# A change to a kernel

A Trainium2 kernel in Tile for eight cores. Each change is traced through the code before it is run; then its result is given, and at the end why.

## The inputs

From the reference program:

~~~python
kernel_name = 'mk_macaron_d1_jaxref_r8_64c3c9'
_drawn_inputs = setup_float32
def setup_float32(seed: int=0):
    np.random.seed(seed)
    _w = jnp.asarray
    def _L0_attn_setup():
        import jax, jax.numpy as jnp
        import numpy as np
        import math
        DIM = 128
        HEADS = 16
        DIM_K = DIM // HEADS
        SEQ = 256
        def _rope_tables(seq_len, dim):
            pos = jnp.arange(seq_len, dtype=jnp.float32)[:, None]
            freqs = jnp.exp(jnp.arange(0, dim, 2, dtype=jnp.float32) * (-math.log(10000.0) / dim))
            ang = pos * freqs
            return (jnp.cos(ang), jnp.sin(ang))
        def _apply_rope(x, cos, sin):
            even = x[..., ::2]
            odd = x[..., 1::2]
            return jnp.concatenate([even * cos - odd * sin, even * sin + odd * cos], axis=-1)
        key = jax.random.key(0)
        ks = jax.random.split(key, 6)
        B, S, D = (2, SEQ, DIM)
        scale = 1.0 / math.sqrt(D)
        return {'x': jax.random.normal(ks[0], (B, S, D), dtype=jnp.float32), 'wq': jax.random.normal(ks[1], (D, D), dtype=jnp.float32) * scale, 'wk': jax.random.normal(ks[2], (D, D), dtype=jnp.float32) * scale, 'wv': jax.random.normal(ks[3], (D, D), dtype=jnp.float32) * scale, 'wo_w': jax.random.normal(ks[4], (D, D), dtype=jnp.float32) * scale, 'wo_b': jax.random.normal(ks[5], (D,), dtype=jnp.float32) * 0.01}
    _L0_attn_in = _L0_attn_setup()
    def _L0_ffn_setup():
        import jax, jax.numpy as jnp
        import numpy as np
        E = 16
        K = 4
        B, S, H, I = (4, 128, 128, 256)
        key = jax.random.key(0)
        k0, k1, k2, k3 = jax.random.split(key, 4)
        scale = 0.02
        return {'hidden_states': jax.random.normal(k0, (B, S, H), jnp.float32), 'router_w': jax.random.normal(k1, (H, E), jnp.float32) * scale, 'router_b': jnp.zeros((E,), jnp.float32), 'w1': jax.random.normal(k2, (E, H, I), jnp.float32) * scale, 'b1': jnp.zeros((E, I), jnp.float32), 'w2': jax.random.normal(k3, (E, I, H), jnp.float32) * scale, 'b2': jnp.zeros((E, H), jnp.float32)}
    _L0_ffn_in = _L0_ffn_setup()
    _d = {'L0_attn_x': _L0_attn_in['x'], 'L0_attn_wq': _L0_attn_in['wq'], 'L0_attn_wk': _L0_attn_in['wk'], 'L0_attn_wv': _L0_attn_in['wv'], 'L0_attn_wo_w': _L0_attn_in['wo_w'], 'L0_attn_wo_b': _L0_attn_in['wo_b'], 'L0_ffn_router_w': _L0_ffn_in['router_w'], 'L0_ffn_router_b': _L0_ffn_in['router_b'], 'L0_ffn_w1': _L0_ffn_in['w1'], 'L0_ffn_b1': _L0_ffn_in['b1'], 'L0_ffn_w2': _L0_ffn_in['w2'], 'L0_ffn_b2': _L0_ffn_in['b2']}
    _x0 = _d['L0_attn_x']
    _d['L0_attn_x'] = jax.random.normal(jax.random.fold_in(jax.random.key(0), 1), (1, 2048, 128), dtype=_x0.dtype)
    del _x0
    return _d
def setup_float32(seed=0):
    import zlib
    import numpy as np
    out = dict(_drawn_inputs(seed))
    spreads = {'L0_ffn_router_b': (0.0, 0.1), 'L0_ffn_b1': (0.0, 0.8), 'L0_ffn_b2': (0.0, 0.1)}
    factors = {'L0_attn_wo_b': 4.698, 'L0_ffn_w1': 2.998, 'L0_ffn_w2': 2.694}
    for name, (base, spread) in spreads.items():
        noise = np.random.default_rng([zlib.crc32(name.encode()), seed]).standard_normal(out[name].shape)
        drawn = base * np.exp(spread * noise) if base else spread * noise
        out[name] = jnp.asarray(drawn.astype(out[name].dtype))
    for name, factor in factors.items():
        out[name] = (out[name] * factor).astype(out[name].dtype)
    return out
def setup_inputs():
    return {k: jnp.asarray(v).astype(jnp.bfloat16) for k, v in setup_float32(0).items()}
~~~

## The kernel

This version passes the check below.

~~~python
import math
import numpy as np
import concourse.bass as bass
from concourse import mybir
BF = mybir.dt.bfloat16
F32 = mybir.dt.float32
U32 = mybir.dt.uint32
ALU = mybir.AluOpType
ACTF = mybir.ActivationFunctionType
AX = mybir.AxisListType
E, I, H = 16, 256, 128
NH, DK = 16, 8
KC = 128 + NH * 9
GROUPS = [list(range(8))]
def input_shard_spec():
    return {"L0_attn_x": (None, ("core_a", "core_b", "hbm"), None)}
def _rope_table():
    pos = np.arange(2048, dtype=np.float32)[:, None]
    freqs = np.exp(np.arange(0, 128, 2, dtype=np.float32) * (-math.log(10000.0) / 128)).astype(np.float32)
    ang = (pos * freqs).astype(np.float32)
    cos, sin = np.cos(ang), np.sin(ang)
    out = np.zeros((8, 128, 2, 256), np.float32)
    for r in range(8):
        for t in range(2):
            rows = r * 256 + 2 * np.arange(128) + t
            for half in range(2):
                out[r, half * 64:(half + 1) * 64, 0, t * 128:(t + 1) * 128] = cos[rows].T
                out[r, half * 64:(half + 1) * 64, 1, t * 128:(t + 1) * 128] = sin[rows].T
    return out.reshape(8, 128, 512)
def _consts():
    ident = np.eye(128, dtype=np.float32)
    mask = np.zeros((128, 4), np.float32)
    mask[np.arange(128), (np.arange(128) // 8) % 4] = 1.0
    iota = np.tile(np.arange(16, dtype=np.uint32), (128, 4)).view(np.float32)
    return np.concatenate([ident, mask, iota], axis=1)
def kernel(tc, ins, outs):
    nc = tc.nc
    x_in = ins["L0_attn_x"]
    rope_dram = nc.inline_tensor(_rope_table(), name="rope_tab")
    const_dram = nc.inline_tensor(_consts(), name="const_tab")
    from contextlib import ExitStack
    with ExitStack() as ctx:
        P = ctx.enter_context(tc.sbuf_pool(name="persist", bufs=1))
        W = ctx.enter_context(tc.sbuf_pool(name="work", bufs=2))
        HB = ctx.enter_context(tc.sbuf_pool(name="hid", bufs=6))
        SM = ctx.enter_context(tc.sbuf_pool(name="small", bufs=4))
        PB = ctx.enter_context(tc.sbuf_pool(name="probs", bufs=4))
        PSP = ctx.enter_context(tc.psum_pool(name="ps", bufs=1))
        count = [0]
        def bank(b, shape, nm, dt=F32):
            count[0] += 1
            return PSP.tile(shape, dt, name=f"{nm}_{count[0]}", offset=2048 * b)
        x_bf = P.tile([128, 2, H], BF, name="x_bf")
        cst = P.tile([128, 196], F32, name="cst")
        ident = cst[:, 0:128]
        maskj = cst[:, 128:132]
        iota4 = cst[:, 132:196].bitcast(U32).rearrange("p (j e) -> p j e", j=4)
        b1p = P.tile([128, I], BF, name="b1p")
        ind = [P.tile([128, 4, 128], BF, name=f"ind{u}") for u in range(4)]
        warm = P.tile([128, 512], BF, name="warm")
        econ = P.tile([128, 3], F32, name="econ")
        nhalf = P.tile([128, 1], F32, name="nhalf")
        w1 = [P.tile([128, 4, I], BF, name=f"w1_{j}") for j in range(4)]
        w2 = [P.tile([128, 4, I], BF, name=f"w2_{j}") for j in range(4)]
        rw = P.tile([128, E], BF, name="rw")
        rwf = P.tile([128, E], F32, name="rwf")
        identb = P.tile([128, 128], BF, name="identb")
        maskT = P.tile([128, 4, 128], BF, name="maskT")
        rb = P.tile([128, E], BF, name="rb")
        b2r = P.tile([16, H], BF, name="b2r")
        wraw = P.tile([128, 4, 128], BF, name="wraw")
        wob = P.tile([128, H], BF, name="wob")
        rope = P.tile([128, 2, 256], F32, name="rope")
        nc.vector.memset(warm[:], 0.0)
        nc.vector.memset(b1p[:], 0.0)
        nc.gpsimd.memset(nhalf[:], -0.5)
        nc.gpsimd.memset(econ[:], math.e)
        def load_w1(j, eng):
            eng.dma_start(out=w1[j][:], in_=ins["L0_ffn_w1"][4 * j:4 * j + 4, :, :].rearrange("e h i -> h e i"))
        def load_w2(j, eng):
            eng.dma_start(out=w2[j][:], in_=ins["L0_ffn_w2"][4 * j:4 * j + 4, :, :].rearrange("e (p c) h -> p e (c h)", c=2))
        def row(ap, n):
            return ap.rearrange("(o e) -> o e", o=1).broadcast_to([128, n])
        pid = nc.partition_id()
        nc.sync.dma_start(out=x_bf[:], in_=x_in[0, :, :].rearrange("(p t) h -> p t h", t=2))
        nc.scalar.dma_start(out=cst[:], in_=const_dram[:, :])
        load_w1(0, nc.sync)
        nc.scalar.dma_start(out=b1p[0:16, :], in_=ins["L0_ffn_b1"][:, :])
        nc.sync.dma_start(out=rw[:], in_=ins["L0_ffn_router_w"][:, :])
        nc.sync.dma_start(out=rb[:], in_=row(ins["L0_ffn_router_b"][:], E))
        nc.scalar.preload_act_table(ACTF.Gelu)
        load_w1(1, nc.sync)
        load_w2(0, nc.sync)
        nc.sync.dma_start(out=b2r[:], in_=ins["L0_ffn_b2"][:, :])
        load_w1(2, nc.sync)
        load_w2(1, nc.sync)
        load_w1(3, nc.sync)
        load_w2(2, nc.sync)
        load_w2(3, nc.sync)
        for u in range(4):
            nc.scalar.copy(out=ind[u][:], in_=ident[:, 4 * u:4 * u + 4].unsqueeze(2).broadcast_to([128, 4, 128]))
            if u == 1:
                nc.scalar.copy(out=rwf[:], in_=rw[:])
        nc.scalar.copy(out=identb[:], in_=ident)
        nc.scalar.copy(out=maskT[:], in_=maskj.unsqueeze(2).broadcast_to([128, 4, 128]))
        nc.sync.dma_start(out=wraw[:, 0, :], in_=ins["L0_attn_wq"][:, :])
        nc.sync.dma_start(out=wraw[:, 1, :], in_=ins["L0_attn_wk"][:, :])
        nc.sync.dma_start(out=wraw[:, 2, :], in_=ins["L0_attn_wv"][:, :])
        nc.sync.dma_start(out=wraw[:, 3, :], in_=ins["L0_attn_wo_w"][:, :])
        nc.sync.dma_start(out=rope[:].rearrange("p a b -> p (a b)"), in_=rope_dram[bass.ds(pid, 1), :, :].rearrange("o p f -> (o p) f"))
        nc.sync.dma_start(out=wob[:], in_=row(ins["L0_attn_wo_b"][:], H))
        pool_pid = nc.gpsimd.partition_id()
        pool_slot = [(pool_pid + (i + 1)) % 8 for i in range(7)]
        def warm_up(n, b):
            wps = bank(b, [128, 512], "wps")
            for _ in range(n):
                nc.tensor.matmul(wps[:], lhsT=warm[:, 0:128], rhs=warm[:], start=True, stop=True)
        warm_up(7, 7)
        def ln_stats(src):
            st = SM.tile([128, 6], F32, tag="st", name="st")
            nc.vector.bn_stats(out=st[:], in_=src)
            mv = SM.tile([128, 2], F32, tag="mv", name="mv")
            nc.vector.bn_aggr(out=mv[:], in_=st[:])
            rs = SM.tile([128, 1], F32, tag="rs", name="rs")
            ve = SM.tile([128, 1], F32, tag="ve", name="ve")
            nc.vector.tensor_scalar_add(ve[:], mv[:, 1:2], 1e-5)
            nc.gpsimd.tensor_tensor(out=rs[:], in0=ve[:], in1=nhalf[:], op=ALU.pow)
            return mv, rs
        def ln_apply(src, dst, mv, rs):
            nc.vector.tensor_scalar(out=dst, in0=src, scalar1=mv[:, 0:1], scalar2=rs[:], op0=ALU.subtract, op1=ALU.mult)
        class Moe:
            def __init__(self, t, xs, nm, ps, hps, pos, engs):
                self.t, self.xs, self.nm = t, xs, f"{nm}{t}"
                self.ps, self.hps, self.pos = ps, hps, pos
                self.xTf_copy, self.c_copy = engs
                self.hT, self.hp, self.po = {}, {}, {}
                self.xT = P.tile([128, H], BF, name=f"xT{self.nm}")
                self.acc = [P.tile([128, H], F32, name=f"acc{self.nm}_{k}") for k in range(3)]
            def pre(self):
                mv, rs = ln_stats(self.xs)
                yield
                xn = W.tile([128, H], F32, tag="xn", name="xn")
                ln_apply(self.xs, xn[:], mv, rs)
                ch = bank(self.ps, [128, 512], "ch")
                pt, pl, pc, pb = ch[:, 0:128], ch[:, 128:144], ch[0:16, 144:272], ch[:, 272:400]
                nc.tensor.transpose(out=pt, in_=xn[:], identity=ident)
                nc.vector.tensor_copy(out=self.xT[:], in_=pt)
                xTf = W.tile([128, H], F32, tag="xTf", name="xTf")
                self.xTf_copy(out=xTf[:], in_=pt)
                yield
                nc.tensor.matmul(pl, lhsT=xTf[:], rhs=rwf[:], start=True, stop=True)
                lg = SM.tile([128, E], F32, tag="lg", name="lg")
                nc.vector.tensor_tensor(out=lg[:], in0=pl, in1=rb[:], op=ALU.add)
                v8 = SM.tile([128, 8], F32, tag="v8", name="v8")
                nc.vector.max(out=v8[:], in_=lg[:])
                z = SM.tile([128, 3], F32, tag="z", name="z")
                nc.vector.tensor_tensor(out=z[:], in0=v8[:, 1:4], in1=v8[:, 0:1].broadcast_to([128, 3]), op=ALU.subtract)
                ez = P.tile([128, 4], F32, name=f"ez{self.nm}")
                nc.gpsimd.memset(ez[:, 0:1], 1.0)
                nc.gpsimd.tensor_tensor(out=ez[:, 1:4], in0=econ[:], in1=z[:], op=ALU.pow)
                i8 = SM.tile([128, 8], U32, tag="i8", name="i8")
                nc.vector.max_index(out=i8[:], in_max=v8[:], in_values=lg[:])
                eq = SM.tile([128, 4, E], F32, tag="eq", name="eq")
                nc.vector.tensor_tensor(out=eq[:], in0=iota4, in1=i8[:, 0:4].unsqueeze(2).broadcast_to([128, 4, E]), op=ALU.is_equal)
                ssum = SM.tile([128, 1], F32, tag="ssum", name="ssum")
                nc.vector.tensor_reduce(out=ssum[:], in_=ez[:], axis=AX.X, op=ALU.add)
                eqw = SM.tile([128, 4, E], F32, tag="eqw", name="eqw")
                nc.vector.tensor_tensor(out=eqw[:], in0=eq[:], in1=ez[:].unsqueeze(2).broadcast_to([128, 4, E]), op=ALU.mult)
                ri = SM.tile([128, 1], F32, tag="ri", name="ri")
                nc.vector.reciprocal(out=ri[:], in_=ssum[:])
                em = SM.tile([128, E], F32, tag="em", name="em")
                nc.vector.tensor_reduce(out=em[:], in_=eqw[:].rearrange("p j e -> p e j"), axis=AX.X, op=ALU.add)
                self.cw = P.tile([128, E], F32, name=f"cw{self.nm}")
                nc.vector.tensor_scalar(out=self.cw[:], in0=em[:], scalar1=ri[:], scalar2=0.5, op0=ALU.mult, op1=ALU.mult)
                yield
                nc.tensor.transpose(out=pc, in_=self.cw[:], identity=ident)
                cT = SM.tile([16, 128], BF, tag="cT", name="cT")
                self.c_copy(out=cT[:], in_=pc)
                yield
                nc.tensor.matmul(pb, lhsT=cT[:], rhs=b2r[:], start=True, stop=True)
                pbS = W.tile([128, H], F32, tag="pbS", name="pbS")
                self.c_copy(out=pbS[:], in_=pb)
                nc.gpsimd.tensor_tensor(out=self.acc[2][:], in0=pbS[:], in1=self.xs, op=ALU.add)
                yield
            def bias(self, u):
                hp = bank(self.hps[u], [128, 2, 4, 128], "hp")
                for c in range(2):
                    nc.tensor.matmul(hp[:, c, :, :], lhsT=b1p[:].rearrange("e (p c) -> e c p", c=2)[:, c, :],
                                     rhs=ind[u][:], start=True, stop=True, skip_group_check=True)
                self.hp[u] = hp
            def l1(self, u):
                if u not in self.hp:
                    self.bias(u)
                hp = self.hp.pop(u)
                for c in range(2):
                    for ee in range(4):
                        wt = w1[u][:, ee, :].rearrange("h (p c) -> h c p", c=2)
                        nc.tensor.matmul(hp[:, c, ee, :], lhsT=wt[:, c, :], rhs=self.xT[:], start=False, stop=True,
                                         skip_group_check=True)
                hT = HB.tile([128, 2, 4, 128], BF, tag="hT", name="hT")
                nc.scalar.activation(out=hT[:].rearrange("p c e n -> p (c e n)"), in_=hp[:].rearrange("p c e n -> p (c e n)"), func=ACTF.Gelu)
                self.hT[u] = hT
            def l2(self, u):
                hT = self.hT.pop(u)
                po = self.po[u] = bank(self.pos[u], [128, 4, H], "po")
                for ee in range(4):
                    for c in range(2):
                        nc.tensor.matmul(po[:, ee, :], lhsT=hT[:, c, ee, :], rhs=w2[u][:, ee, c * 128:(c + 1) * 128],
                                         start=(c == 0), stop=(c == 1))
            def add(self, u):
                po = self.po.pop(u)
                for ee in range(4):
                    e = 4 * u + ee
                    cw = self.cw[:, e:e + 1]
                    if ee == 3 and u < 3:
                        tmp = W.tile([128, H], F32, tag="tmp", name="tmp")
                        nc.scalar.activation(out=tmp[:], in_=po[:, ee, :], func=ACTF.Copy, scale=cw)
                        nc.gpsimd.tensor_tensor(out=self.acc[2][:], in0=self.acc[2][:], in1=tmp[:], op=ALU.add)
                        continue
                    acc = self.acc[ee % 2]
                    if u == 0 and ee < 2:
                        nc.vector.tensor_scalar(out=acc[:], in0=po[:, ee, :], scalar1=cw, scalar2=None, op0=ALU.mult)
                    else:
                        nc.vector.scalar_tensor_tensor(out=acc[:], in0=po[:, ee, :], scalar=cw, in1=acc[:],
                                                       op0=ALU.mult, op1=ALU.add)
                    if ee == 1 and u == 3:
                        nc.vector.tensor_tensor(out=acc[:], in0=acc[:], in1=self.acc[2][:], op=ALU.add)
            def final(self, dst):
                nc.vector.tensor_tensor(out=dst, in0=self.acc[0][:], in1=self.acc[1][:], op=ALU.add)
        def step(g, n=1):
            for _ in range(n):
                next(g, None)
        wT = P.tile([128, 6, 128], BF, name="wT")
        def prep_weights():
            pw = bank(7, [128, 4, 128], "pw", BF)
            for i in range(4):
                nc.tensor.transpose(out=pw[:, i, :], in_=wraw[:, i, :], identity=identb[:])
            yield
            for i in range(2):
                pt = pw[:, i, :].rearrange("p (e two) -> p two e", two=2)
                for half in range(2):
                    nc.scalar.copy(out=wT[:, 2 * i, 64 * half:64 * half + 64], in_=pt[:, half, :])
                nc.scalar.mul(wT[:, 2 * i + 1, 0:64], pt[:, 1, :], -1.0)
                nc.scalar.copy(out=wT[:, 2 * i + 1, 64:128], in_=pt[:, 0, :])
            nc.scalar.copy(out=wT[:, 4:6, :], in_=pw[:, 2:4, :])
        x1 = [P.tile([128, H], F32, name=f"x1_{t}") for t in range(2)]
        kv_own = [P.tile([128, KC], BF, name=f"kv_own{t}") for t in range(2)]
        kv_rem = [P.tile([128, 8, KC], BF, name=f"kv_rem{t}") for t in range(2)]
        kv_ord = [[P.tile([128, KC], BF, name=f"kv_ord{t}_{i}") for i in range(7)] for t in range(2)]
        qm = [P.tile([128, 4, 128], BF, name=f"qm{t}") for t in range(2)]
        for t in range(2):
            nc.gpsimd.memset(kv_own[t][:, 128:KC], 1.0)
        def heads(ap, d):
            return ap.rearrange("p (h d) -> p h d", h=NH)
        def qkv(t, cc):
            mv, rs = ln_stats(x1[t][:])
            xn = W.tile([128, H], BF, tag="xnb", name="xnb")
            ln_apply(x1[t][:], xn[:], mv, rs)
            ps = bank(6, [128, 2, 512], "qkvps")
            pt = ps[:, 0, 0:64].bitcast(BF)
            pk = ps[:, 0, 128:384].rearrange("p (a n) -> p a n", a=2)
            pv_ = ps[:, 0, 384:512]
            pq = ps[:, 1, 0:256].rearrange("p (a n) -> p a n", a=2)
            nc.tensor.transpose(out=pt, in_=xn[:], identity=identb[:])
            xT2 = W.tile([128, H], BF, tag="xT2", name="xT2")
            nc.vector.tensor_copy(out=xT2[:], in_=pt)
            yield
            for ab in range(2):
                nc.tensor.matmul(pk[:, ab, :], lhsT=wT[:, 2 + ab, :], rhs=xT2[:], start=True, stop=True)
            nc.tensor.matmul(pv_, lhsT=xT2[:], rhs=wT[:, 4, :], start=True, stop=True)
            for ab in range(2):
                nc.tensor.matmul(pq[:, ab, :], lhsT=wT[:, ab, :], rhs=xT2[:], start=True, stop=True)
            nc.scalar.copy(out=heads(kv_own[t][:, 128:KC], 9)[:, :, 0:8], in_=heads(pv_, 8))
            t1 = W.tile([128, 2, 128], F32, tag="t1", name="t1")
            nc.vector.tensor_tensor(out=t1[:], in0=pk, in1=rope[:, :, t * 128:(t + 1) * 128], op=ALU.mult)
            nc.vector.tensor_tensor(out=kv_own[t][:, 0:128], in0=t1[:, 0, :], in1=t1[:, 1, :], op=ALU.add)
            recv = cc.sems[t]
            inc = cc.remote_dma_broadcast_einops(kv_rem[t][:], kv_own[t][:], remote_sem=recv, repeat="R p f -> S p R f")
            cc.wait_inc(recv, inc, acquire=[kv_rem[t][:]])
            t2 = W.tile([128, 2, 128], F32, tag="t2", name="t2")
            nc.vector.tensor_tensor(out=t2[:], in0=pq, in1=rope[:, :, t * 128:(t + 1) * 128], op=ALU.mult)
            qT = W.tile([128, 128], BF, tag="qT", name="qT")
            nc.vector.tensor_tensor(out=qT[:], in0=t2[:, 0, :], in1=t2[:, 1, :], op=ALU.add)
            nc.vector.tensor_tensor(out=qm[t][:], in0=qT[:].unsqueeze(1).broadcast_to([128, 4, 128]), in1=maskT[:], op=ALU.mult)
            yield
        def reorder(t):
            for i in range(7):
                nc.gpsimd.tensor_copy(out=kv_ord[t][i][:], in_=kv_rem[t][:, bass.ds(pool_slot[i], 1), :].rearrange("p o f -> p (o f)"))
        scale = 1.0 / math.sqrt(DK)
        att = [P.tile([128, H], BF, name=f"att{t}") for t in range(2)]
        x2 = [P.tile([128, H], F32, name=f"x2_{t}") for t in range(2)]
        xw = [P.tile([128, H], F32, name=f"xw_{t}") for t in range(2)]
        class Attn:
            lag = []
            turn = 0
            def __init__(self, qt):
                self.qt = qt
                self.pv = bank(4 + qt, [128, NH, 9], "pv")
                self.n = 0
            def half(self, src):
                half, kT, vv = self.n % 2, src[:, 0:128], heads(src[:, 128:KC], 9)
                first, last = self.n == 0, self.n == 31
                self.n += 1
                sc = bank((0, 2, 6)[Attn.turn % 3], [128, 2, 4, 128], "sc")
                Attn.turn += 1
                for gg in range(2):
                    g = 2 * half + gg
                    nc.tensor.matmul(sc[:, gg, :, :], lhsT=kT[32 * g:32 * g + 32, :], rhs=qm[self.qt][32 * g:32 * g + 32, :, :], start=True, stop=True)
                pr = PB.tile([128, 8, 128], BF, tag="pr", name="pr")
                nc.scalar.activation(out=pr[:], in_=sc[:].rearrange("p a b c -> p (a b) c"), func=ACTF.Exp, scale=scale)
                def pv():
                    for hh in range(8):
                        h = 8 * half + hh
                        nc.tensor.matmul(self.pv[:, h, :], lhsT=pr[:, hh, :], rhs=vv[:, h, :], start=(first and hh == 0), stop=(last and hh == 7), skip_group_check=True)
                Attn.lag.append(pv)
                while len(Attn.lag) > 2:
                    Attn.lag.pop(0)()
            @staticmethod
            def drain():
                while Attn.lag:
                    Attn.lag.pop(0)()
        def post(qt, at):
            pv = at.pv
            rc = SM.tile([128, NH], F32, tag="rc", name="rc")
            nc.vector.reciprocal(out=rc[:], in_=pv[:, :, 8])
            nc.vector.tensor_tensor(out=heads(att[qt][:], 8), in0=pv[:, :, 0:8], in1=rc[:].unsqueeze(2).broadcast_to([128, NH, DK]), op=ALU.mult)
            yield
            ps = bank(4 + qt, [128, 512], "wops")
            pt, po = ps[:, 0:64].bitcast(BF), ps[:, 64:192]
            nc.tensor.transpose(out=pt, in_=att[qt][:], identity=identb[:])
            aT = W.tile([128, H], BF, tag="aT", name="aT")
            nc.vector.tensor_copy(out=aT[:], in_=pt)
            yield
            nc.tensor.matmul(po, lhsT=aT[:], rhs=wT[:, 5, :], start=True, stop=True)
            nc.vector.tensor_tensor(out=x2[qt][:], in0=po, in1=xw[qt][:], op=ALU.add)
            yield
        ET = mybir.EngineType
        ctx.enter_context(tc.manual_schedule(engines={ET.PE, ET.Activation, ET.Pool, ET.SP}))
        act, dve = nc.scalar.copy, nc.vector.tensor_copy
        mA = Moe(0, x_bf[:, 0, :], "a", 6, (0, 2, 4, 0), (4, 5, 4, 5), (act, act))
        mB = Moe(1, x_bf[:, 1, :], "a", 7, (2, 0, 2, 0), (4, 5, 4, 5), (act, act))
        gA, gB = mA.pre(), mB.pre()
        step(gA)
        step(gB)
        mA.bias(0)
        step(gA)
        step(gB)
        mA.bias(1)
        mA.l1(0)
        step(gA)
        mA.l1(1)
        step(gB)
        mA.l1(2)
        mA.l1(3)
        mB.l1(0)
        step(gA)
        mA.l2(0)
        step(gA)
        mA.add(0)
        mB.l1(1)
        step(gB)
        mA.l2(1)
        mA.add(1)
        step(gB)
        mB.l1(2)
        mA.l2(2)
        mA.add(2)
        pw = prep_weights()
        step(pw)
        mA.l2(3)
        mA.add(3)
        mA.final(x1[0][:])
        mB.l1(3)
        step(pw)
        with tc.collective(replica_groups=GROUPS, shared_outs=[kv_rem[0][:], kv_rem[1][:]], sems=2) as cc:
            qA, qB = (qkv(t, cc) for t in range(2))
            mB.l2(0)
            mB.l2(1)
            step(qA)
            mB.add(0)
            step(qA)
            mB.add(1)
            mB.l2(2)
            mB.add(2)
            mB.l2(3)
            mB.add(3)
            mB.final(x1[1][:])
            a0 = Attn(0)
            a0.half(kv_own[0])
            a0.half(kv_own[0])
            step(qB)
            reorder(0)
            step(qB)
            reorder(1)
        for t in range(2):
            nc.gpsimd.tensor_tensor(out=xw[t][:], in0=x1[t][:], in1=wob[:], op=ALU.add)
        for i in range(7):
            a0.half(kv_ord[0][i])
            a0.half(kv_ord[0][i])
        a0.half(kv_own[1])
        a0.half(kv_own[1])
        for i in range(7):
            a0.half(kv_ord[1][i])
            a0.half(kv_ord[1][i])
        a1 = Attn(1)
        mA = Moe(0, x2[0][:], "b", 4, (2, 6, 0, 2), (4, 6, 7, 4), (dve, dve))
        mB = Moe(1, x2[1][:], "b", 5, (0, 2, 0, 2), (6, 7, 4, 6), (dve, act))
        def rest(m, t, at):
            yield from post(t, at)
            yield from m.pre()
        rA, rB = rest(mA, 0, a0), rest(mB, 1, a1)
        srcs = [kv_own[0], kv_own[1]] + [kv_ord[t][i] for t in range(2) for i in range(7)]
        for i, src in enumerate(srcs):
            a1.half(src)
            a1.half(src)
            if i >= 1:
                step(rA)
        for _ in rA:
            pass
        warm_up(2, 4)
        mA.l1(0)
        Attn.lag.pop(0)()
        mA.l1(1)
        Attn.drain()
        y = [P.tile([128, H], BF, name=f"y{t}") for t in range(2)]
        yall = [P.tile([128, 8, H], BF, name=f"yall{t}") for t in range(2)]
        with tc.collective(replica_groups=GROUPS, shared_outs=[yall[0][:], yall[1][:]], sems=2) as cc:
            def send(t):
                inc = cc.remote_dma_broadcast_einops(yall[t][:], y[t][:], remote_sem=cc.sems[t], repeat="R p f -> S p R f")
                cc.wait_inc(cc.sems[t], inc, acquire=[yall[t][:]])
            step(rB)
            mA.l1(2)
            step(rB)
            step(rB)
            mA.l1(3)
            step(rB)
            mA.l2(0)
            mA.add(0)
            mA.l2(1)
            step(rB)
            mA.add(1)
            mB.l1(0)
            step(rB)
            mA.l2(2)
            mA.add(2)
            mB.l1(1)
            mA.l2(3)
            mA.add(3)
            mA.final(y[0][:])
            mB.l1(2)
            step(rB)
            mB.l2(0)
            step(rB)
            send(0)
            mB.add(0)
            mB.l1(3)
            mB.l2(1)
            mB.add(1)
            mB.l2(2)
            mB.add(2)
            mB.l2(3)
            mB.add(3)
            mB.final(y[1][:])
            send(1)
        for t in range(2):
            nc.sync.dma_start(out=outs[0][0, :, :].rearrange("(r p t) h -> t p r h", r=8, t=2)[t], in_=yall[t][:])
~~~

## The check

Each version is built for the chip and then run in the instruction-level simulator with its race detector on. The run must end, and the outputs must be finite and agree with the reference within bounds. A version can fail by a data race, a semaphore race, a deadlock, NaN or inf, wrong values, a read of memory that it has not written, or a refusal by the build. The simulator fills memory that was never written with NaN and refuses most reads of bytes that still belong to an earlier tile. Tile gives a tile its slot at its first write; tiles of one tag take their slots in the order in which the code first writes them, while other ready work may be reordered; a deadlock over slots is found when the kernel is built.

## Change 1, to the kernel above

~~~diff
--- before.py
+++ after.py
@@ -43,6 +43,7 @@
         P = ctx.enter_context(tc.sbuf_pool(name="persist", bufs=1))
         W = ctx.enter_context(tc.sbuf_pool(name="work", bufs=2))
         HB = ctx.enter_context(tc.sbuf_pool(name="hid", bufs=6))
+        JB = ctx.enter_context(tc.sbuf_pool(name="hidj", bufs=10))
         SM = ctx.enter_context(tc.sbuf_pool(name="small", bufs=4))
         PB = ctx.enter_context(tc.sbuf_pool(name="probs", bufs=4))
         PSP = ctx.enter_context(tc.psum_pool(name="ps", bufs=1))
@@ -56,7 +57,8 @@
         maskj = cst[:, 128:132]
         iota4 = cst[:, 132:196].bitcast(U32).rearrange("p (j e) -> p j e", j=4)
         b1p = P.tile([128, I], BF, name="b1p")
-        ind = [P.tile([128, 4, 128], BF, name=f"ind{u}") for u in range(4)]
+        b1T = P.tile([128, 2, E], F32, name="b1T")
+        ind = [P.tile([128, 4, 128], BF, name=f"ind{u}") for u in range(3)]
         warm = P.tile([128, 512], BF, name="warm")
         econ = P.tile([128, 3], F32, name="econ")
         nhalf = P.tile([128, 1], F32, name="nhalf")
@@ -83,30 +85,25 @@
             return ap.rearrange("(o e) -> o e", o=1).broadcast_to([128, n])
         pid = nc.partition_id()
         nc.sync.dma_start(out=x_bf[:], in_=x_in[0, :, :].rearrange("(p t) h -> p t h", t=2))
-        nc.scalar.dma_start(out=cst[:], in_=const_dram[:, :])
+        nc.scalar.dma_start(out=b1p[0:16, :], in_=ins["L0_ffn_b1"][:, :])
+        nc.sync.dma_start(out=cst[:], in_=const_dram[:, :])
+        for i, n in enumerate(("wq", "wk", "wv", "wo_w")):
+            nc.scalar.dma_start(out=wraw[:, i, :], in_=ins["L0_attn_" + n][:, :])
         load_w1(0, nc.sync)
-        nc.scalar.dma_start(out=b1p[0:16, :], in_=ins["L0_ffn_b1"][:, :])
         nc.sync.dma_start(out=rw[:], in_=ins["L0_ffn_router_w"][:, :])
         nc.sync.dma_start(out=rb[:], in_=row(ins["L0_ffn_router_b"][:], E))
         nc.scalar.preload_act_table(ACTF.Gelu)
         load_w1(1, nc.sync)
+        load_w1(2, nc.sync)
         load_w2(0, nc.sync)
         nc.sync.dma_start(out=b2r[:], in_=ins["L0_ffn_b2"][:, :])
-        load_w1(2, nc.sync)
+        load_w1(3, nc.sync)
         load_w2(1, nc.sync)
-        load_w1(3, nc.sync)
         load_w2(2, nc.sync)
         load_w2(3, nc.sync)
-        for u in range(4):
+        nc.vector.tensor_copy(out=identb[:], in_=ident)
+        for u in range(3):
             nc.scalar.copy(out=ind[u][:], in_=ident[:, 4 * u:4 * u + 4].unsqueeze(2).broadcast_to([128, 4, 128]))
-            if u == 1:
-                nc.scalar.copy(out=rwf[:], in_=rw[:])
-        nc.scalar.copy(out=identb[:], in_=ident)
-        nc.scalar.copy(out=maskT[:], in_=maskj.unsqueeze(2).broadcast_to([128, 4, 128]))
-        nc.sync.dma_start(out=wraw[:, 0, :], in_=ins["L0_attn_wq"][:, :])
-        nc.sync.dma_start(out=wraw[:, 1, :], in_=ins["L0_attn_wk"][:, :])
-        nc.sync.dma_start(out=wraw[:, 2, :], in_=ins["L0_attn_wv"][:, :])
-        nc.sync.dma_start(out=wraw[:, 3, :], in_=ins["L0_attn_wo_w"][:, :])
         nc.sync.dma_start(out=rope[:].rearrange("p a b -> p (a b)"), in_=rope_dram[bass.ds(pid, 1), :, :].rearrange("o p f -> (o p) f"))
         nc.sync.dma_start(out=wob[:], in_=row(ins["L0_attn_wo_b"][:], H))
         pool_pid = nc.gpsimd.partition_id()
@@ -115,7 +112,7 @@
             wps = bank(b, [128, 512], "wps")
             for _ in range(n):
                 nc.tensor.matmul(wps[:], lhsT=warm[:, 0:128], rhs=warm[:], start=True, stop=True)
-        warm_up(7, 7)
+        warm_up(6, 7)
         def ln_stats(src):
             st = SM.tile([128, 6], F32, tag="st", name="st")
             nc.vector.bn_stats(out=st[:], in_=src)
@@ -129,12 +126,12 @@
         def ln_apply(src, dst, mv, rs):
             nc.vector.tensor_scalar(out=dst, in0=src, scalar1=mv[:, 0:1], scalar2=rs[:], op0=ALU.subtract, op1=ALU.mult)
         class Moe:
-            def __init__(self, t, xs, nm, ps, hps, pos, engs):
+            def __init__(self, t, xs, nm, xT, ps, hps, pos, engs):
                 self.t, self.xs, self.nm = t, xs, f"{nm}{t}"
                 self.ps, self.hps, self.pos = ps, hps, pos
                 self.xTf_copy, self.c_copy = engs
-                self.hT, self.hp, self.po = {}, {}, {}
-                self.xT = P.tile([128, H], BF, name=f"xT{self.nm}")
+                self.hT, self.hp, self.po, self.added, self.pooled = {}, {}, {}, 0, False
+                self.xT = xT[:, t * 128:(t + 1) * 128]
                 self.acc = [P.tile([128, H], F32, name=f"acc{self.nm}_{k}") for k in range(3)]
             def pre(self):
                 mv, rs = ln_stats(self.xs)
@@ -144,7 +141,7 @@
                 ch = bank(self.ps, [128, 512], "ch")
                 pt, pl, pc, pb = ch[:, 0:128], ch[:, 128:144], ch[0:16, 144:272], ch[:, 272:400]
                 nc.tensor.transpose(out=pt, in_=xn[:], identity=ident)
-                nc.vector.tensor_copy(out=self.xT[:], in_=pt)
+                nc.vector.tensor_copy(out=self.xT, in_=pt)
                 xTf = W.tile([128, H], F32, tag="xTf", name="xTf")
                 self.xTf_copy(out=xTf[:], in_=pt)
                 yield
@@ -180,7 +177,7 @@
                 nc.tensor.matmul(pb, lhsT=cT[:], rhs=b2r[:], start=True, stop=True)
                 pbS = W.tile([128, H], F32, tag="pbS", name="pbS")
                 self.c_copy(out=pbS[:], in_=pb)
-                nc.gpsimd.tensor_tensor(out=self.acc[2][:], in0=pbS[:], in1=self.xs, op=ALU.add)
+                self.pool_add(pbS)
                 yield
             def bias(self, u):
                 hp = bank(self.hps[u], [128, 2, 4, 128], "hp")
@@ -195,54 +192,72 @@
                 for c in range(2):
                     for ee in range(4):
                         wt = w1[u][:, ee, :].rearrange("h (p c) -> h c p", c=2)
-                        nc.tensor.matmul(hp[:, c, ee, :], lhsT=wt[:, c, :], rhs=self.xT[:], start=False, stop=True,
+                        nc.tensor.matmul(hp[:, c, ee, :], lhsT=wt[:, c, :], rhs=self.xT, start=False, stop=True,
                                          skip_group_check=True)
                 hT = HB.tile([128, 2, 4, 128], BF, tag="hT", name="hT")
                 nc.scalar.activation(out=hT[:].rearrange("p c e n -> p (c e n)"), in_=hp[:].rearrange("p c e n -> p (c e n)"), func=ACTF.Gelu)
-                self.hT[u] = hT
+                self.hT[u] = [[hT[:, c, ee, :] for c in range(2)] for ee in range(4)]
             def l2(self, u):
                 hT = self.hT.pop(u)
                 po = self.po[u] = bank(self.pos[u], [128, 4, H], "po")
                 for ee in range(4):
                     for c in range(2):
-                        nc.tensor.matmul(po[:, ee, :], lhsT=hT[:, c, ee, :], rhs=w2[u][:, ee, c * 128:(c + 1) * 128],
+                        nc.tensor.matmul(po[:, ee, :], lhsT=hT[ee][c], rhs=w2[u][:, ee, c * 128:(c + 1) * 128],
                                          start=(c == 0), stop=(c == 1))
+            def pool_add(self, what):
+                acc = self.acc[2][:]
+                nc.gpsimd.tensor_tensor(out=acc, in0=acc if self.pooled else self.xs, in1=what[:], op=ALU.add)
+                self.pooled = True
             def add(self, u):
                 po = self.po.pop(u)
+                self.added += 1
                 for ee in range(4):
                     e = 4 * u + ee
                     cw = self.cw[:, e:e + 1]
-                    if ee == 3 and u < 3:
+                    if ee == 3 and self.added < 4:
                         tmp = W.tile([128, H], F32, tag="tmp", name="tmp")
                         nc.scalar.activation(out=tmp[:], in_=po[:, ee, :], func=ACTF.Copy, scale=cw)
-                        nc.gpsimd.tensor_tensor(out=self.acc[2][:], in0=self.acc[2][:], in1=tmp[:], op=ALU.add)
+                        self.pool_add(tmp)
                         continue
                     acc = self.acc[ee % 2]
-                    if u == 0 and ee < 2:
+                    if self.added == 1 and ee < 2:
                         nc.vector.tensor_scalar(out=acc[:], in0=po[:, ee, :], scalar1=cw, scalar2=None, op0=ALU.mult)
                     else:
                         nc.vector.scalar_tensor_tensor(out=acc[:], in0=po[:, ee, :], scalar=cw, in1=acc[:],
                                                        op0=ALU.mult, op1=ALU.add)
-                    if ee == 1 and u == 3:
+                    if ee == 1 and self.added == 4:
                         nc.vector.tensor_tensor(out=acc[:], in0=acc[:], in1=self.acc[2][:], op=ALU.add)
             def final(self, dst):
                 nc.vector.tensor_tensor(out=dst, in0=self.acc[0][:], in1=self.acc[1][:], op=ALU.add)
+        def joint(ms, xT, e, b):
+            u, ee = e // 4, e % 4
+            hp = bank(b, [128, 2, 256], "hj")
+            hT = JB.tile([128, 2, 256], BF, tag="hj", name="hj")
+            for c in range(2):
+                nc.tensor.matmul(hp[:, c, :], lhsT=w1[u][:, ee, :].rearrange("h (p c) -> h c p", c=2)[:, c, :], rhs=xT[:], start=True, stop=True)
+            for c in range(2):
+                nc.scalar.activation(out=hT[:, c, :], in_=hp[:, c, :], func=ACTF.Gelu, bias=b1T[:, c, e:e + 1])
+            for m in ms:
+                m.hT.setdefault(u, []).append([hT[:, c, m.t * 128:(m.t + 1) * 128] for c in range(2)])
         def step(g, n=1):
             for _ in range(n):
                 next(g, None)
         wT = P.tile([128, 6, 128], BF, name="wT")
         def prep_weights():
-            pw = bank(7, [128, 4, 128], "pw", BF)
+            pw = bank(5, [128, 6, 128], "pw", BF)
+            for c in range(2):
+                nc.tensor.transpose(out=pw[:, 4 + c, :], in_=b1p[:].rearrange("e (p c) -> e c p", c=2)[:, c, :], identity=identb[:])
             for i in range(4):
                 nc.tensor.transpose(out=pw[:, i, :], in_=wraw[:, i, :], identity=identb[:])
+            nc.scalar.copy(out=b1T[:], in_=pw[:, 4:6, 0:E])
             yield
             for i in range(2):
                 pt = pw[:, i, :].rearrange("p (e two) -> p two e", two=2)
-                for half in range(2):
-                    nc.scalar.copy(out=wT[:, 2 * i, 64 * half:64 * half + 64], in_=pt[:, half, :])
-                nc.scalar.mul(wT[:, 2 * i + 1, 0:64], pt[:, 1, :], -1.0)
-                nc.scalar.copy(out=wT[:, 2 * i + 1, 64:128], in_=pt[:, 0, :])
+                nc.vector.tensor_copy(out=wT[:, 2 * i, :].rearrange("p (two e) -> p two e", two=2), in_=pt)
+                nc.vector.tensor_scalar(out=wT[:, 2 * i + 1, 0:64], in0=pt[:, 1, :], scalar1=-1.0, scalar2=None, op0=ALU.mult)
+                nc.vector.tensor_copy(out=wT[:, 2 * i + 1, 64:128], in_=pt[:, 0, :])
             nc.scalar.copy(out=wT[:, 4:6, :], in_=pw[:, 2:4, :])
+            yield
         x1 = [P.tile([128, H], F32, name=f"x1_{t}") for t in range(2)]
         kv_own = [P.tile([128, KC], BF, name=f"kv_own{t}") for t in range(2)]
         kv_rem = [P.tile([128, 8, KC], BF, name=f"kv_rem{t}") for t in range(2)]
@@ -252,24 +267,27 @@
             nc.gpsimd.memset(kv_own[t][:, 128:KC], 1.0)
         def heads(ap, d):
             return ap.rearrange("p (h d) -> p h d", h=NH)
-        def qkv(t, cc):
+        def qkv(t, cc, qb):
             mv, rs = ln_stats(x1[t][:])
             xn = W.tile([128, H], BF, tag="xnb", name="xnb")
             ln_apply(x1[t][:], xn[:], mv, rs)
-            ps = bank(6, [128, 2, 512], "qkvps")
-            pt = ps[:, 0, 0:64].bitcast(BF)
-            pk = ps[:, 0, 128:384].rearrange("p (a n) -> p a n", a=2)
-            pv_ = ps[:, 0, 384:512]
-            pq = ps[:, 1, 0:256].rearrange("p (a n) -> p a n", a=2)
+            pt = bank(qb[0], [128, 128], "qkvt", BF)[:]
             nc.tensor.transpose(out=pt, in_=xn[:], identity=identb[:])
             xT2 = W.tile([128, H], BF, tag="xT2", name="xT2")
             nc.vector.tensor_copy(out=xT2[:], in_=pt)
             yield
+            kv = bank(qb[0], [128, 512], "kvps")
+            pk, pv_ = kv[:, 0:256].rearrange("p (a n) -> p a n", a=2), kv[:, 256:384]
             for ab in range(2):
                 nc.tensor.matmul(pk[:, ab, :], lhsT=wT[:, 2 + ab, :], rhs=xT2[:], start=True, stop=True)
             nc.tensor.matmul(pv_, lhsT=xT2[:], rhs=wT[:, 4, :], start=True, stop=True)
-            for ab in range(2):
-                nc.tensor.matmul(pq[:, ab, :], lhsT=wT[:, ab, :], rhs=xT2[:], start=True, stop=True)
+            def q_mm():
+                pq = bank(qb[1], [128, 2, 128], "qps")
+                for ab in range(2):
+                    nc.tensor.matmul(pq[:, ab, :], lhsT=wT[:, ab, :], rhs=xT2[:], start=True, stop=True)
+                return pq
+            if qb[1] != qb[0]:
+                pq = q_mm()
             nc.scalar.copy(out=heads(kv_own[t][:, 128:KC], 9)[:, :, 0:8], in_=heads(pv_, 8))
             t1 = W.tile([128, 2, 128], F32, tag="t1", name="t1")
             nc.vector.tensor_tensor(out=t1[:], in0=pk, in1=rope[:, :, t * 128:(t + 1) * 128], op=ALU.mult)
@@ -277,8 +295,11 @@
             recv = cc.sems[t]
             inc = cc.remote_dma_broadcast_einops(kv_rem[t][:], kv_own[t][:], remote_sem=recv, repeat="R p f -> S p R f")
             cc.wait_inc(recv, inc, acquire=[kv_rem[t][:]])
+            if qb[1] == qb[0]:
+                yield
+                pq = q_mm()
             t2 = W.tile([128, 2, 128], F32, tag="t2", name="t2")
-            nc.vector.tensor_tensor(out=t2[:], in0=pq, in1=rope[:, :, t * 128:(t + 1) * 128], op=ALU.mult)
+            nc.vector.tensor_tensor(out=t2[:], in0=pq[:], in1=rope[:, :, t * 128:(t + 1) * 128], op=ALU.mult)
             qT = W.tile([128, 128], BF, tag="qT", name="qT")
             nc.vector.tensor_tensor(out=qT[:], in0=t2[:, 0, :], in1=t2[:, 1, :], op=ALU.add)
             nc.vector.tensor_tensor(out=qm[t][:], in0=qT[:].unsqueeze(1).broadcast_to([128, 4, 128]), in1=maskT[:], op=ALU.mult)
@@ -337,53 +358,58 @@
         ET = mybir.EngineType
         ctx.enter_context(tc.manual_schedule(engines={ET.PE, ET.Activation, ET.Pool, ET.SP}))
         act, dve = nc.scalar.copy, nc.vector.tensor_copy
-        mA = Moe(0, x_bf[:, 0, :], "a", 6, (0, 2, 4, 0), (4, 5, 4, 5), (act, act))
-        mB = Moe(1, x_bf[:, 1, :], "a", 7, (2, 0, 2, 0), (4, 5, 4, 5), (act, act))
+        xT = P.tile([128, 256], BF, name="xT_a")
+        mA = Moe(0, x_bf[:, 0, :], "a", xT, 6, (0, 2), (2, 3, 2, 3), (act, act))
+        mB = Moe(1, x_bf[:, 1, :], "a", xT, 7, (4, 0), (2, 3, 2, 3), (act, act))
         gA, gB = mA.pre(), mB.pre()
+        pw = prep_weights()
         step(gA)
         step(gB)
+        nc.scalar.copy(out=rwf[:], in_=rw[:])
+        nc.gpsimd.tensor_copy(out=maskT[:], in_=maskj.unsqueeze(2).broadcast_to([128, 4, 128]))
         mA.bias(0)
         step(gA)
         step(gB)
+        step(pw)
+        mA.l1(0)
         mA.bias(1)
-        mA.l1(0)
         step(gA)
         mA.l1(1)
         step(gB)
-        mA.l1(2)
-        mA.l1(3)
-        mB.l1(0)
+        step(pw)
+        for e in range(8, 12):
+            joint((mA, mB), xT, e, (4, 5, 0, 1)[e % 4])
         step(gA)
         mA.l2(0)
+        mA.add(0)
+        joint((mA, mB), xT, 12, 4)
         step(gA)
-        mA.add(0)
-        mB.l1(1)
-        step(gB)
         mA.l2(1)
         mA.add(1)
+        joint((mA, mB), xT, 13, 5)
         step(gB)
-        mB.l1(2)
         mA.l2(2)
         mA.add(2)
-        pw = prep_weights()
-        step(pw)
+        joint((mA, mB), xT, 14, 0)
+        joint((mA, mB), xT, 15, 1)
+        step(gB)
+        mB.l2(2)
+        mB.l1(0)
         mA.l2(3)
         mA.add(3)
         mA.final(x1[0][:])
-        mB.l1(3)
-        step(pw)
+        mB.add(2)
         with tc.collective(replica_groups=GROUPS, shared_outs=[kv_rem[0][:], kv_rem[1][:]], sems=2) as cc:
-            qA, qB = (qkv(t, cc) for t in range(2))
+            qA, qB = qkv(0, cc, (6, 7)), qkv(1, cc, (5, 5))
+            mB.l1(1)
+            mB.l2(3)
+            step(qA)
+            mB.add(3)
             mB.l2(0)
-            mB.l2(1)
             step(qA)
             mB.add(0)
-            step(qA)
+            mB.l2(1)
             mB.add(1)
-            mB.l2(2)
-            mB.add(2)
-            mB.l2(3)
-            mB.add(3)
             mB.final(x1[1][:])
             a0 = Attn(0)
             a0.half(kv_own[0])
@@ -397,14 +423,17 @@
         for i in range(7):
             a0.half(kv_ord[0][i])
             a0.half(kv_ord[0][i])
+            if i == 1:
+                step(qB)
         a0.half(kv_own[1])
         a0.half(kv_own[1])
         for i in range(7):
             a0.half(kv_ord[1][i])
             a0.half(kv_ord[1][i])
         a1 = Attn(1)
-        mA = Moe(0, x2[0][:], "b", 4, (2, 6, 0, 2), (4, 6, 7, 4), (dve, dve))
-        mB = Moe(1, x2[1][:], "b", 5, (0, 2, 0, 2), (6, 7, 4, 6), (dve, act))
+        xT = P.tile([128, 256], BF, name="xT_b")
+        mA = Moe(0, x2[0][:], "b", xT, 4, (2, 6, 0), (4, 3, 4, 3), (dve, dve))
+        mB = Moe(1, x2[1][:], "b", xT, 5, (0, 6, 0), (4, 3, 4, 3), (dve, act))
         def rest(m, t, at):
             yield from post(t, at)
             yield from m.pre()
@@ -432,34 +461,36 @@
             mA.l1(2)
             step(rB)
             step(rB)
-            mA.l1(3)
-            step(rB)
             mA.l2(0)
+            step(rB)
             mA.add(0)
+            step(rB)
             mA.l2(1)
+            joint((mA, mB), xT, 12, 2)
             step(rB)
             mA.add(1)
-            mB.l1(0)
-            step(rB)
             mA.l2(2)
             mA.add(2)
-            mB.l1(1)
+            joint((mA, mB), xT, 13, 6)
+            joint((mA, mB), xT, 14, 7)
+            joint((mA, mB), xT, 15, 2)
+            mB.l1(0)
+            step(rB)
             mA.l2(3)
             mA.add(3)
             mA.final(y[0][:])
+            send(0)
+            mB.l1(1)
+            mB.l2(3)
+            step(rB)
+            mB.add(3)
+            mB.l2(0)
+            mB.add(0)
             mB.l1(2)
-            step(rB)
-            mB.l2(0)
-            step(rB)
-            send(0)
-            mB.add(0)
-            mB.l1(3)
             mB.l2(1)
             mB.add(1)
             mB.l2(2)
             mB.add(2)
-            mB.l2(3)
-            mB.add(3)
             mB.final(y[1][:])
             send(1)
         for t in range(2):
~~~

### Trace

1. The diff, hunk by hunk.
   - Pool `JB`, 10 buffers, is added. `b1T` [128,2,16] F32 is added. `ind` drops from 4 tiles to 3.
   - Loads are reordered. `cst` moves to the sync queue and `wraw` to the scalar queue. `identb` becomes a vector copy. The `rwf` and `maskT` writes move out. `warm_up` goes from 7 to 6.
   - `Moe` gets a shared `xT` [128,256], a counter `added` and a flag `pooled`. `self.hT[u]` becomes nested slices. `pool_add` is new.
   - `joint` uses one bank and tag `hj`. `prep_weights` moves to bank 5 and also makes `b1T`; its `wT` copies move to vector.
   - `qkv` takes banks `qb`, splits one PSUM tile into three, and may yield before the q matmul.
   - The order in both MoE phases changes, with new bank tuples; `step(qB)` appears in the a0 loop; `send(0)` comes earlier.

2. Initial loads. All of `w1` 0..3 and `w2` 0..3 are still loaded. The loop over `("wq", "wk", "wv", "wo_w")` fills `wraw[:, 0..3, :]`. `b1p` is zeroed by vector over 128 partitions before the DMA to rows 0:16, so the 128-row transposes read written bytes. `rwf` is written after the first steps and first read in the third `step(gA)`. `maskT` is written by gpsimd from SBUF and first read in `qkv`. `identb` precedes its first reader, `prep_weights`.

3. Does anything use `ind[3]`? `bias(u)` runs only from `bias` and `l1`. In phase a, mA and mB use u = 0, 1; in phase b both use u = 0, 1, 2. The tuples `(0, 2)` and `(2, 6, 0)` have exactly those lengths. No index goes out of range.

4. Bias in `joint`. The transpose of `b1p[:].rearrange("e (p c) -> e c p", c=2)[:, c, :]` gives `pw[p, 4+c, e] = b1[e, 2p+c]`, and `b1T` copies columns 0:E. The matmul's stationary operand is `w1` with the same `(p c)` split, so partition p of half c is hidden unit 2p+c; `w2` is loaded with that split too. The bias is a [128,1] pointer, which the Trainium skill allows for an ACTIVATE. The transposes write runs of 128 two-byte elements at step 1, so every pair is an aligned word. `pw` is 6·128·2 = 1536 bytes, inside bank 5.

5. `hp` in `joint` is 2·256·4 = 2048 bytes, one bank. The c=1 matmul with `start=True` clears the bank's bits but not its data, and c=0 is already a complete single matmul. Both halves survive.

6. Phase a banks, in PE order:
   - `hp` A0 takes 0-1, `ch` A 6, `ch` B 7 (after `wps`), `pw` 5. `l1(0)` Gelu reads 0-1. `hp` A1 takes 2-3 and is read by its Gelu. The second `step(pw)` ends `pw`.
   - Joints 8, 9, 10, 11 take 4, 5, 0, 1: bank 5 after `pw`, 0 and 1 after A0.
   - `l2(0)` takes 2, after A1. Joint 12 takes 4, `l2(1)` 3, joint 13 5. `mA.l2(2)` takes 2 after `add(0)`; joints 14 and 15 take 0 and 1.
   - `mB.l2(2)` takes 2 after `mA.add(2)`. `mB.l1(0)` takes 4-5 after joints 12 and 13. `mA.l2(3)` takes 3 after `add(1)`.
   - `mB.l1(1)` takes 0-1 after joints 14 and 15; `mB.l2(3)` 3 after `mA.add(3)`; `mB.l2(0)` 2 after `mB.add(2)`; `mB.l2(1)` 3 after `mB.add(3)`.
   Every earlier tile's last reader stands before the next tile's first write, so in-order PE and Activation streams form no cycle. Between each `bias` and its `l1`, no other `start=True` touches those banks.

7. `qkv`. For qA, `qkvt` and then `kvps` use bank 6, free once the fifth `step(gA)` read `pb`; `qps` uses 7, free after the fifth `step(gB)`. For qB everything is in bank 5, last used by `hp` B0. Is `pq` read before assignment? With `(5, 5)` it is assigned after the extra yield; with `(6, 7)` before. The broadcast and `wait_inc` stay before that yield, so `reorder(1)` still follows its wait. The third `step(qB)` at `i == 1` runs q and writes `qm[1]`, first read by `a1`. It uses no `cc`. `a1`'s `pv` takes bank 5 later. The W tags `xT2`, `t2` and `qT` have two tiles over two slots.

8. Attention. `sc` cycles 0-1, 2-3, 6-7. Turn 0 follows the B1 Gelu, turn 1 follows `mB.add(0)` and `add(1)`, turn 2 follows qA. a0's `pv` in bank 4 is first written at the third half, after the B0 Gelu.

9. Accumulators. mA's first `pool_add` is with `tmp` in `add(0)`, before `pbS`; `pooled` is False, so `in0` is `self.xs` and `acc[2]` is written, not read. `pbS` then adds to it. For mB, `pbS` is first. mB's order in phase a is 2, 3, 0, 1: `added == 1` at u=2 initialises `acc[0]` and `acc[1]`, and `added == 4` at u=1 folds in `acc[2]` after three `tmp` adds and `pbS`. Phase b's 3, 0, 1, 2 behaves alike. Each expert is added once: 4·3 plus three by Pool and the last by vector is 16.

10. Phase b. The generator needs 3 + 5 = 8 steps. `step(rB)` occurs once, then twice, then before `mA.add(0)`, before `mA.l2(1)`, after joint 12, after `mB.l1(0)` and after `mB.l2(3)`: eight. The fifth writes `xT[:, 128:256]`; does joint 12, which reads all of `xT[:]`, come later? It does. The sixth makes `cw` before `mB.add(3)`; the eighth does `pb` before it too.

11. Phase b banks. The last turns 61, 62, 63 used 2, 6, 0, and A0, A1, A2 take 2-3, 6-7, 0-1 in turn. `l2(0)` takes 4, after `ch` and `wps`; `wops` and `ch` B take 5 after `post(1)` read a1's `pv`. `l2(1)` takes 3 and joint 12 takes 2, both after the A0 Gelu. `l2(2)` takes 4 after `add(0)`. Joints 13 and 14 take 6 and 7 after A1; joint 15 takes 2 after joint 12's Gelu. `mB.l1(0)` takes 0-1 after A2. `mA.l2(3)` takes 3 after `add(1)`. `mB.l1(1)` takes 6-7 after joints 13 and 14. `mB.l2(3)` takes 3 after `mA.add(3)`, `mB.l2(0)` takes 4 after `mA.add(2)`, `l2(1)` 3, `l2(2)` 4. All are free in program order.

12. Slots. `hj` has 8 + 4 = 12 tiles over 10 slots; tiles 11 and 12 reuse those of experts 8 and 9, whose `l2(2)` readers ran in phase a. `hT` has 10 tiles over 6; the seventh, b's A2, reuses a's A0. `JB` adds 10 KiB against roughly 1 KiB saved, far from the limit. `xT_a` and `xT_b` have distinct names, as the repeated `ez` tiles do.

13. `send(0)` moves before `mB.l1(1)`. `y[0]` is written by `mA.final` just before, every core runs the same order, and each tile keeps its own `cc.sems[t]`. No core needs a peer's later work to reach it.

14. Weighing. No fault was found. The riskiest new access is joint 12 of phase b reading the whole `xT[:]`; the fifth `step(rB)`, with `nc.vector.tensor_copy(out=self.xT, in_=pt)`, closes it. What remains is how the builder treats one-bank tiles replacing a two-bank one, and no printed line speaks against it. The forecast is a pass.

Verdict before the run: it passes the check (chance of passing: 88 in 100).

### Result

The version passed the check.

## Why change 1 passed

A near version read memory that it had not written, or went out of bounds:

~~~text
concourse.bass_interp.WorkerFailure: Worker process crashed during simulation: 1 (exit code 1), 2 (exit code 1), 3 (exit code 1), 4 (exit code 1), 5 (exit code 1), 6 (exit code 1), 7 (exit code 1), 8 (exit code 1)
Worker 1 raised RuntimeError: Attempt to read data for sbuf tensor acca0_2_223 (id: 65) accessed memory that's uninitialized
(The other workers' errors are in this exception's `raised`, and on stderr.)
~~~

From that version to this one:

~~~diff
--- before.py
+++ after.py
@@ -131,5 +131,5 @@
                 self.ps, self.hps, self.pos = ps, hps, pos
                 self.xTf_copy, self.c_copy = engs
-                self.hT, self.hp, self.po, self.added = {}, {}, {}, 0
+                self.hT, self.hp, self.po, self.added, self.pooled = {}, {}, {}, 0, False
                 self.xT = xT[:, t * 128:(t + 1) * 128]
                 self.acc = [P.tile([128, H], F32, name=f"acc{self.nm}_{k}") for k in range(3)]
@@ -178,5 +178,5 @@
                 pbS = W.tile([128, H], F32, tag="pbS", name="pbS")
                 self.c_copy(out=pbS[:], in_=pb)
-                nc.gpsimd.tensor_tensor(out=self.acc[2][:], in0=pbS[:], in1=self.xs, op=ALU.add)
+                self.pool_add(pbS)
                 yield
             def bias(self, u):
@@ -205,4 +205,8 @@
                         nc.tensor.matmul(po[:, ee, :], lhsT=hT[ee][c], rhs=w2[u][:, ee, c * 128:(c + 1) * 128],
                                          start=(c == 0), stop=(c == 1))
+            def pool_add(self, what):
+                acc = self.acc[2][:]
+                nc.gpsimd.tensor_tensor(out=acc, in0=acc if self.pooled else self.xs, in1=what[:], op=ALU.add)
+                self.pooled = True
             def add(self, u):
                 po = self.po.pop(u)
@@ -214,5 +218,5 @@
                         tmp = W.tile([128, H], F32, tag="tmp", name="tmp")
                         nc.scalar.activation(out=tmp[:], in_=po[:, ee, :], func=ACTF.Copy, scale=cw)
-                        nc.gpsimd.tensor_tensor(out=self.acc[2][:], in0=self.acc[2][:], in1=tmp[:], op=ALU.add)
+                        self.pool_add(tmp)
                         continue
                     acc = self.acc[ee % 2]
~~~

The place most likely to break was mA's third accumulator in the first MoE phase. The change places `mA.add(0)` before the fifth `step(gA)`. That generator stage makes `pbS` and, in the near version, ran `nc.gpsimd.tensor_tensor(out=self.acc[2][:], in0=pbS[:], in1=self.xs, op=ALU.add)`, the only instruction that writes `acc[2]` without reading it. In `add(0)`, expert 3 takes the branch `ee == 3 and self.added < 4`, whose Pool add in the near version had `in0=self.acc[2][:]`. Pool is listed in `manual_schedule`, and that read came first in the code, on bytes nobody had written. The message names `acca0_2_223`: phase "a", token half 0, accumulator 2.

`pool_add` removes the dependence on order: `in0=acc if self.pooled else self.xs` makes whichever add comes first read `self.xs` and write `acc[2]`; later ones accumulate. The kernel before the change was safe because its fifth `step(gA)` stood before `mA.add(0)`. The deciding rule comes from the check and the message: a Pool add's read of never-written SBUF is refused.

The bank reuse, the joint tiles reading both halves of `xT` and the move of `send(0)` also hold.

On a chip. No chip run of this version is shown, and a pass in the simulator leaves that open.

The trace in hindsight. The forecast was right. Step 9 decided it: mA's first `pool_add` "is with `tmp` in `add(0)`, before `pbS`", with `in0` being `self.xs`. It closed the exact risk that the near version's message shows, although step 14 ranked joint 12's read of `xT[:]` as riskier.

Step 10 is also sound: the eight `step(rB)` calls match three stages of `post` and five of `pre`, and the fifth writes mB's half of `xT` before joint 12.

One clause of step 1 is too broad: it says that the `wT` copies of `prep_weights` move to vector, but `nc.scalar.copy(out=wT[:, 4:6, :], in_=pw[:, 2:4, :])` stays on the scalar engine. Nothing in the verdict rests on it. The pass settles, for the simulator, step 14's doubt about one-bank tiles replacing a two-bank tile.

To carry over. When a change moves an accumulating add ahead of the instruction that used to initialise the accumulator, find the first access in the new order for each instance and check that it writes without reading.
